# A change to a kernel

A Trainium2 kernel in raw Bass. Each change is traced through the code before it is run; then its result is given, and at the end why.

## The inputs

From the reference program:

~~~python
kernel_name = 'mk_gnn_resnorm_d4_gnn_r32_f0f7fb'
~~~

The reference program's inputs, by name, type and shape:

~~~text
x: float32 [3125, 64]
src: int32 [103125]
dst: int32 [103125]
edge_attr_3: float32 [103125, 3]
edge_attr_32: float32 [103125, 32]
edge_attr_64: float32 [103125, 64]
edge_weight: float32 [103125]
L0_gnn_w_proj: float32 [4, 64, 64]
L0_gnn_radial_score: float32 [4, 64]
L0_gnn_tangential_score: float32 [4, 64]
L0_gnn_radial_distance_scale: float32 []
L0_gnn_w_out: float32 [64, 64]
L1_gnn_w_l: float32 [3, 64, 64]
L1_gnn_b_l: float32 [3, 64]
L1_gnn_w_r: float32 [3, 64, 64]
L1_gnn_gamma: float32 [3, 64]
L1_gnn_beta: float32 [3, 64]
L1_gnn_w_res: float32 [64, 64]
L1_gnn_b_res: float32 [64]
L1_gnn_w_fc: float32 [64, 64]
L1_gnn_b_fc: float32 [64]
L2_gnn_WQ: float32 [64, 64]
L2_gnn_bQ: float32 [64]
L2_gnn_WK: float32 [64, 64]
L2_gnn_bK: float32 [64]
L2_gnn_WV: float32 [64, 64]
L2_gnn_bV: float32 [64]
L2_gnn_WO: float32 [64, 64]
L2_gnn_bO: float32 [64]
L2_gnn_We1: float32 [32, 32]
L2_gnn_be1: float32 [32]
L2_gnn_We2: float32 [32, 8]
L2_gnn_be2: float32 [8]
~~~

## The kernel

This version passes the check below. Parts that the changes do not touch are left out, as marked.

~~~python
import concourse.bass as bass
from concourse import mybir
from contextlib import ExitStack, contextmanager
F32 = mybir.dt.float32
BF16 = mybir.dt.bfloat16
F8 = mybir.dt.float8e4
F16 = mybir.dt.float16
I32 = mybir.dt.int32
ALU = mybir.AluOpType
ACT = mybir.ActivationFunctionType
AX = mybir.AxisListType.X
RMAX = bass.bass_isa.ReduceOp.max
P = 128
N, E, F = 3125, 103125, 64
NW = 25
NP = NW * P
FULLW, RESTW = N // P, N % P
H0, H2, DK = 4, 8, 8
# ... lines 19 to 22 left out
ED = 32
U = 5
TILES = -(-E // P)
TAIL0 = TILES * P - E
G = 3
TURN = 2 * G
TT = TILES + TURN
CH = -(-TT // P)
HW = 2 * NW
Q, QN = 4, 16
KEY = NW * QN
# ... lines 34 to 45 left out
MOST_EXACT = 15.0
# ... lines 47 to 86 left out
class Chain:
    def __init__(self, eng, sem, base=0):
        self.eng, self.sem, self.n, self.base = eng, sem, 0, base
    def __call__(self, ins):
        ins.then_inc(self.sem, 1)
        self.n += 1
        self.eng.wait_ge(self.sem, self.base + self.n)
# ... lines 94 to 97 left out
def node_linear(nc, ph, tag, src, weights, fin, fout, bias, dst, scale=None):
# ... lines 99 to 108 left out
            def _(pool):
                with pool.Fori(0, NW // U) as i:
                    pool.wait_ge(s_turned_ps, i + 1)
                    pool.tensor_copy(staged[:, :, :], src[:, bass.ds(i * U, U), 0:fin]).then_inc(s_staged, 1)
# ... lines 113 to 128 left out
            def _(act):
                act.sem_inc(s_turned, 1)
                act.sem_inc(s_out_ps, 1)
                with act.Fori(0, NW // U) as i:
                    act.wait_ge(s_turned_ps, i + 2)
                    act.wait_ge(s_out_ps, i + 1)
                    act.copy(turned[0:fin, :, :], turned_ps[0:fin, 0:U, :]).then_inc(s_turned, 1)
# ... lines 136 to 166 left out
def build(nc, a, out):
    with Phase(nc, "all") as whole:
# ... lines 169 to 190 left out
        over_most = sb("over_most", [P, 2])
# ... lines 192 to 205 left out
        most = sb("most", [P, H0 * H2])
# ... lines 207 to 225 left out
        def loop_windows(eng, body, before=None, after=None, again=None):
# ... lines 227 to 245 left out
                def _(sp):
                    if there:
                        sp.dma_start(spilled, kept).then_inc(s, 16)
                    else:
                        sp.dma_start(kept, spilled).then_inc(s, 16)
                    sp.wait_ge(s, 16)
            nc.all_engine_barrier()
        def node_iota(ph):
            iota = ph.sb("iota", [P, P])
            starts = ph.sb("starts", [P, NW])
            s = ph.sem("s_iota")
            with nc.Block() as block:
                @block.gpsimd
                def _(pool):
                    pool.iota(iota[:, :], [[1, P]], base=0, channel_multiplier=0,
                              allow_small_or_imprecise_dtypes=True).then_inc(s, 1)
                    pool.iota(starts[:, :], [[P, NW]], base=0, channel_multiplier=0,
                              allow_small_or_imprecise_dtypes=True).then_inc(s, 1)
                    pool.wait_ge(s, 2)
# ... lines 265 to 271 left out
                def _(sp):
                    sp.dma_start(src_i[:, :], src_kept).then_inc(s, 16)
                    sp.dma_start(dst_f[:, :], dst_kept).then_inc(s, 16)
                    sp.wait_ge(s, 32)
            nc.all_engine_barrier()
            return src_i, dst_f
        def edge_sums(ph, tag, table, weights, out, tables, iotas):
            src_i, dst_f = tables
            iota, starts = iotas
# ... lines 281 to 287 left out
            with Phase(nc, tag) as px:
                acc = px.ps("acc", [P, 2 * BANK])
                s_zero, s_used, s_idx, s_seen, s_rows, s_steps, s_ready, s_free = (
                    px.sem(n) for n in ("s_zero", "s_used", "s_idx", "s_seen", "s_rows", "s_steps", "s_ready", "s_free"))
                with nc.Block() as block:
# ... lines 293 to 304 left out
                    def _(dve):
# ... lines 306 to 308 left out
                        def body(w, t, v, end):
# ... lines 310 to 315 left out
                            dve.tensor_scalar(into[:, :], iota[:, :], rel[:, 0:1], None, ALU.is_equal).then_inc(s_steps, 1)
                            if weights is None:
                                dve.tensor_copy(values[:, 0:F], rows[:, :]).then_inc(s_steps, 1)
                            else:
                                of = weights[:, bass.ds(t, 1), :].squeeze(1)
# ... lines 321 to 347 left out
        def subtract_largest(ph, tag, scores, target, dst_f, iotas):
            iota, starts = iotas
# ... lines 350 to 356 left out
            with Phase(nc, tag) as px:
                s_steps, s_low, s_top, s_steps2, s_seen, s_matched = (
                    px.sem(n) for n in ("s_steps", "s_low", "s_top", "s_steps2", "s_seen", "s_matched"))
                def match(dve, w, t, s, n):
# ... lines 361 to 363 left out
                    dve.tensor_scalar(into[:, :], iota[:, :], rel[:, 0:1], None, ALU.is_equal).then_inc(s, 1)
                    dve.wait_ge(s, n + 1)
                with nc.Block() as block:
                    @block.gpsimd
                    def _(pool):
                        def body(w, t, v, end):
                            pool.wait_ge(s_low, v + 1)
                            pool.sem_inc(s_seen, 1)
                            pool.partition_all_reduce(tops[:, :, :].rearrange("p h n -> p (h n)"),
                                                      spread_out[:, :, :].rearrange("p h n -> p (h n)"), P, RMAX).then_inc(s_top, 1)
                        loop_windows(pool, body)
# ... lines 375 to 403 left out
        with Phase(nc, "first") as first:
# ... lines 405 to 409 left out
            with Borrowed(nc, "setup", flat) as ph:
                x_in = ph.sb("x_in", [P, NW, F])
                lens = ph.sb("lens", [P, TT])
                with Borrowed(nc, "strips", flat, ph.at) as pt:
# ... lines 414 to 419 left out
                    ramp_i = pt.sb("ramp_i", [P, HW * Q], I32)
                    strip = pt.sb("strip", [P, 4, HW * Q])
# ... lines 422 to 424 left out
                    touch = [pt.sb(f"touch{n}", [P, CH, HW * Q]) for n in range(3)]
                    reach = pt.sb("reach", [P, 2, HW * Q])
                    reach_all = pt.sb("reach_all", [P, 2, HW * Q])
# ... lines 428 to 433 left out
                    lo_i = pt.sb("lo_i", [P, HW * Q], I32)
# ... lines 435 to 440 left out
                        pt.sem(n) for n in ("s_zero", "s_ld", "s_pool", "s_ch", "s_floats", "s_turned", "s_reach", "s_all",
                                            "s_copied", "s_kept", "s_tables"))
                    def rows_of(ap):
                        return ap.rearrange("p (c i) -> p c i", i=P)
                    with nc.Block() as block:
                        @block.sync
                        def _(sp):
# ... lines 448 to 456 left out
                            with nc.allow_non_contiguous_dma("rows"):
# ... lines 458 to 465 left out
                        def _(pool):
                            step = Chain(pool, s_pool)
                            step(pool.memset(ident[:, :], 0.0))
                            step(pool.affine_select(out=ident[:, :], in_=ident[:, :], compare_op=ALU.not_equal, fill=1.0,
                                                    base=0, pattern=[[-1, P]], channel_multiplier=1))
                            step(pool.iota(ramp_i[:, :], [[QN, HW * Q]], base=0, channel_multiplier=0))
                            step(pool.tensor_copy(strip[:, 0, :], ramp_i[:, :]))
                            step(pool.iota(tile_i[:, :], [[P, CH]], base=1, channel_multiplier=1))
                            step(pool.tensor_copy(tile_f[:, 0, :], tile_i[:, :]))
                            step(pool.iota(sixes_i[:, :], [[TURN, MOST_TURNS]], base=0, channel_multiplier=0))
# ... lines 476 to 480 left out
                        def _(dve):
# ... lines 482 to 498 left out
                            def by_tile(ap):
                                return ap.unsqueeze(1).broadcast_to([P, CH, HW * Q])
                            step(dve.tensor_tensor(touch[0], over(ends[:, 0, :], HW * Q), by_tile(strip[:, 0, :]), ALU.is_ge))
                            step(dve.tensor_tensor(touch[1], over(ends[:, 1, :], HW * Q), by_tile(strip[:, 1, :]), ALU.is_le))
                            step(dve.tensor_tensor(touch[0], touch[0], touch[1], ALU.mult))
                            for n in range(2):
                                step(dve.tensor_tensor(touch[1 + n], touch[0], over(tile_f[:, n, :], HW * Q), ALU.mult))
# ... lines 506 to 523 left out
                            step(dve.tensor_reduce(half[:, 0, :], strip[:, 3, :].rearrange("p (w q) -> p w q", q=Q), AX, ALU.max))
# ... lines 525 to 528 left out
                            step(dve.tensor_reduce(win[:, 0, :], lo.rearrange("p (w q) -> p w q", q=2 * Q), AX, ALU.min))
                            step(dve.tensor_reduce(win[:, 1, :], top.rearrange("p (w q) -> p w q", q=2 * Q), AX, ALU.max))
# ... lines 531 to 547 left out
                            by_strip = lo.rearrange("p (w q) -> p w q", q=Q)
                            step(dve.tensor_tensor(by_strip, by_strip, over(half[:, 1, :], Q), ALU.min))
# ... lines 550 to 559 left out
                            los = lo_i[:, :].rearrange("p (w q) -> p q w", q=Q)
# ... lines 561 to 581 left out
                        def _(pe):
                            pe.wait_ge(s_f, 1)
                            pe.wait_ge(s_pool, 8)
                            for n in range(3):
                                for c in range(CH):
                                    last = nc.tensor.transpose(turn_ps[:, n, c * P:(c + 1) * P], row[:, n, c * P:(c + 1) * P],
                                                               ident[:, :])
                            last.then_inc(s_turned, 1)
                        @block.scalar
                        def _(act):
                            act.wait_ge(s_turned, 1)
                            act.copy(src_i[:, :], turn_ps[:, 0, 0:TT]).then_inc(s_copied, 1)
                            act.copy(dst_f[:, :], turn_ps[:, 1, 0:TT]).then_inc(s_copied, 1)
                            act.copy(lens[:, :], turn_ps[:, 2, 0:TT]).then_inc(s_copied, 1)
# ... lines 596 to 612 left out
                with nc.Block() as block:
                    @block.sync
                    def _(sp):
# ... lines 616 to 619 left out
                        with nc.allow_non_contiguous_dma("rows"):
# ... lines 621 to 624 left out
                    def _(dve):
                        step = Chain(dve, s_ch)
                        dve.wait_ge(s_ld, 96)
                        for n in range(2):
                            step(dve.tensor_tensor(prod[:, :, :], w_proj[:, :, :], score[:, n].rearrange("p (h f) -> p h f", f=F), ALU.mult))
                            step(dve.tensor_reduce(u[:, n * H0:(n + 1) * H0], prod[:, :, :], AX, ALU.add))
                        step(dve.tensor_scalar(neg_c[:, :], neg_c[:, :], -1.0, None, ALU.mult))
                        step(dve.tensor_scalar(lens[:, :], lens[:, :], neg_c[:, 0:1], None, ALU.mult))
                node_linear(nc, lambda nc, tag: Borrowed(nc, tag, flat, ph.at), "l0", x_in, u[:, :], F, A0, None, logits)
                with nc.Block() as block:
                    @block.sync
                    def _(sp):
                        sp.wait_ge(s_less, 1)
                        with nc.allow_non_contiguous_dma("table rows"):
# ... lines 639 to 645 left out
                    def _(pool):
                        pool.wait_ge(s_top, 1)
                        pool.partition_all_reduce(top_all[:, :, :].rearrange("p a n -> p (a n)"),
                                                  top[:, :, :].rearrange("p a n -> p (a n)"), P, RMAX).then_inc(s_all, 1)
# ... lines 650 to 691 left out
            with Phase(nc, "edges0") as ph:
                no_rows = ph.sb("no_rows", [P, P], F16)
                ramp = ph.sb("ramp", [P, KEY], F16)
                places = ph.sb("places", [P, P], BF16)
                nodes = ph.sb("nodes", [P, P])
                strip_key = ph.sb("strip_key", [P, Q])
                idx = ph.sb("idx", [P, 2 * TURN], I32)
                rows = ph.sb("rows", [P, 2 * TURN, ROW0])
                low = ph.sb("low", [P, 2, Q, P], BF16)
                cell = ph.sb("cell", [P, 2, Q, KEY], BF16)
# ... lines 702 to 704 left out
                hidden = ph.sb("hidden", [P, 4, P])
                bias_out = ph.sb("bias_out", [P, 4, 4 * H2])
                most_new = ph.sb("most_new", [P, 4 * H2])
                w1 = ph.sb("w1", [P, P])
                w2 = ph.sb("w2", [P, 4 * H2])
                b1 = ph.sb("b1", [P, 1])
                radial_out = ph.sb("radial_out", [P, ROW0])
                cells_ps = ph.ps("cells_ps", [P, Q, BANK])
# ... lines 713 to 717 left out
                over_bias = ph.sb("over_bias", [P, 1])
                over_now = ph.sb("over_now", [P, 2])
# ... lines 720 to 722 left out
                s_w, s_zero, s_iota, s_strip, s_idx, s_seen, s_fro, s_into, s_half, s_landed = (
                    ph.sem(n) for n in ("s_w", "s_zero", "s_iota", "s_strip", "s_idx", "s_seen", "s_one_hots", "s_into",
                                        "s_half_done", "s_landed"))
                s_attr, s_attr_ps, s_attr_t, s_hid_ps, s_hid, s_bias_ps, s_bias, s_most, s_bias_st = (
                    ph.sem(n) for n in ("s_attr", "s_attr_ps", "s_attr_t", "s_hidden_ps", "s_hidden", "s_bias_ps", "s_bias",
                                        "s_most", "s_bias_stored"))
                s_evac, s_radial, s_radial_st, s_seen_act = (
# ... lines 730 to 766 stand in the diff
                    return bias_kept[first_row, :].rearrange("(s p j) h -> p s (j h)", p=P, j=4)
                with nc.Block() as block:
# ... lines 769 to 774 stand in the diff
                                pool.wait_ge(s_half, 4 * i + g + 1)
                                pool.sem_inc(s_seen, 1)
                                for j in range(G):
                                    n = G * g + j
                                    pool.indirect_dma_start(rows[:, n, :], None, table0,
                                                            bass.IndirectOffsetOnAxis(ap=idx[:, n:n + 1], axis=0)).then_inc(s_rows[g], 16)
                    @block.sync
# ... lines 782 to 787 stand in the diff
                                sp.sem_inc(s_landed, 1)
                    @block.vector
                    def _(dve):
# ... lines 791 to 796 stand in the diff
                            dve.tensor_reduce(tans[:, col, :].squeeze(1), tan_ps[:, 0:3 * TAN].rearrange("p (n c) -> p c n", n=3), AX,
                                              ALU.add).then_inc(s_tan_read, 1)
                        def read_over(n, other):
                            dve.wait_ge(s_over, n + 1)
                            dve.sem_inc(s_seen_dve, 1)
                            dve.tensor_tensor(over_most[:, other:other + 1], over_most[:, other:other + 1], over_now[:, other:other + 1],
                                              ALU.max).then_inc(s_over_read, 1)
                        dve.sem_inc(s_into, 1)
                        with dve.Fori(0, NW) as w:
                            for side in range(2):
                                hw = dve.snap(2 * w + side)
# ... lines 808 to 817 left out
                                if side == 0:
                                    dve.tensor_scalar(nodes[:, :], nodes[:, :], float(P), None, ALU.add).then_inc(s_strip, 1)
                                dve.tensor_scalar(strip_key[:, :], strip_key[:, :], float(Q * KEY), None, ALU.add).then_inc(s_strip, 1)
                                dve.wait_ge(s_strip, 3 * w + 2 + side)
                                dve.sem_inc(s_seen_dve, 1)
                                with dve.Fori(cum, end) as v:
                                    done = dve.snap(v - cum)
                                    here = dve.snap(rlo + TURN * done)
                                    base = least(dve, here, TILES)
# ... lines 827 to 829 left out
                                    tiles = [[in_range(dve.snap(lo[q] + 2 * done + h), 0, TT - 1, "strips stay within the tiles") for q in range(Q)]
                                             for h in range(2)]
                                    at_once(dve, base, base_next, slot_next, *tiles[0], *tiles[1])
                                    for h in range(2):
# ... lines 834 to 838 left out
                                        for q in range(Q):
                                            dve.tensor_scalar(low[:, h, q, :], places[:, :], src_low[:, bass.ds(tile[q], 1)], None, ALU.is_equal)
                                            last = dve.tensor_scalar(cell[:, h, q, :], ramp[:, :], strip_key[:, q:q + 1],
                                                                     key[:, bass.ds(tile[q], 1)], ALU.add, ALU.is_equal)
                                        last.then_inc(s_fro, 1)
                                        for j in range(G):
                                            t = dve.snap(base + h * G + j)
                                            last = dve.tensor_scalar(into_w[:, h, j, :], nodes[:, :], dst_f[:, bass.ds(t, 1)],
                                                                     weight[:, bass.ds(t, 1)], ALU.is_equal, ALU.mult)
                                        last.then_inc(s_into, 1)
                                dve.wait_ge(s_bias, 2 * w + side + 1)
                                dve.tensor_reduce(most_new[:, :], bias_out[:, :, :].rearrange("p s c -> p c s"), AX, ALU.max).then_inc(s_most, 1)
                                dve.wait_ge(s_most, 2 * w + side + 1)
# ... lines 852 to 861 stand in the diff
                            dve.wait_ge(s_most, HW + b + 1)
                            dve.tensor_tensor(most[:, :], most[:, :], most_new[:, :], ALU.max).then_inc(s_most_all, 1)
                        dve.wait_ge(s_most_all, HW + 3)
                    @block.tensor
                    def _(pe):
# ... lines 867 to 877 left out
                        def to_hidden(m):
                            pe.wait_ge(s_attr_t, m + 2)
                            pe.wait_ge(s_hid, m + 1)
                            nc.tensor.matmul(hidden_ps[:, :, :], w1[:, :], attr_t[:, :, :], start=True, stop=True).then_inc(s_hid_ps, 1)
                        def to_bias(m):
                            pe.wait_ge(s_hid, m + 1)
                            pe.wait_ge(s_bias, m + 1)
                            for s in range(4):
                                last = nc.tensor.matmul(bias_ps[:, s, 0:4 * H2], hidden[:, s, :], w2[:, :], start=True, stop=True)
                            last.then_inc(s_bias_ps, 1)
                        def tan(n, side, blocks):
                            pe.wait_ge(s_tan_read, n + 1)
                            if side == 0:
                                pe.wait_ge(s_kept, 32 * blocks + 32)
                            pe.sem_inc(s_seen_pe, 1)
                            for c in range(NW):
                                last = nc.tensor.matmul(tan_ps[:, 0:3 * TAN], last_count[:, c, :],
# ... lines 895 to 900 stand in the diff
                                hw = pe.snap(2 * w + side)
                                cum, end = turn_range(pe, bass.ds(hw, 1))
                                turn_attr(2 * w + side)
                                pe.wait_ge(s_evac, 2 * w + side + 1)
                                for q in range(Q):
                                    nc.tensor.matmul(cells_ps[:, q, 0:KEY], no_rows[:, :], ramp[:, :], start=True, stop=True)
                                if side == 0:
                                    pe.wait_ge(s_radial, w + 1)
                                    nc.tensor.matmul(radial_ps[:, 0:ROW0], no_rows[:, :], ramp[:, 0:ROW0], start=True, stop=True)
                                with pe.Fori(cum, end) as v:
                                    slot = pe.snap((v & 1) * TURN)
                                    for h in range(2):
                                        pe.wait_ge(s_fro, 2 * v + h + 1)
                                        for q in range(Q):
                                            nc.tensor.matmul(cells_ps[:, q, 0:KEY], low[:, h, q, :], cell[:, h, q, :], start=False, stop=True,
# ... lines 916 to 920 left out
                                                                    rows[:, bass.ds(slot + h * G + j, 1), :].squeeze(1),
                                                                    start=False, stop=True, skip_group_check=True)
                                        last.then_inc(s_half, 1)
# ... lines 924 to 936 stand in the diff
                        act.sem_inc(s_attr_t, 1)
                        act.sem_inc(s_bias, 1)
                        def load_attr(first_edge):
# ... lines 940 to 943 left out
                        def silu(m):
                            act.wait_ge(s_hid_ps, m + 1)
                            act.wait_ge(s_bias_ps, m + 1)
                            act.activation(hidden[:, :, :], hidden_ps[:, :, :], ACT.Silu, bias=b1[:, 0:1]).then_inc(s_hid, 1)
                        def keep_bias(m, first_row):
                            act.wait_ge(s_bias_ps, m + 1)
                            act.wait_ge(s_most, m + 1)
                            act.wait_ge(s_bias_st, 16 * m + 16)
                            act.copy(bias_out[:, :, :], bias_ps[:, :, 0:4 * H2]).then_inc(s_bias, 1)
# ... lines 953 to 958 stand in the diff
                        act.sem_inc(s_over, 1)
                        with act.Fori(0, NW) as w:
                            for side in range(2):
                                hw = act.snap(2 * w + side)
                                cum, end = turn_range(act, bass.ds(hw, 1))
                                keep_attr(2 * w + side)
                                load_attr(bass.ds(least(act, act.snap((hw + 1) * BATCH), E - BATCH), BATCH))
                                act.wait_ge(s_half, 2 * end + 4)
                                if side == 0:
                                    act.wait_ge(s_kept, 32 * w + 32)
                                act.sem_inc(s_seen_fp8, 1)
                                mine = this_count[:, :, side * HALF:(side + 1) * HALF]
                                act.copy(mine.rearrange("p c (q d) -> p q c d", d=QN),
                                         cells_ps[:, :, 0:KEY].rearrange("p q (c d) -> p q c d", d=QN), saturate=True).then_inc(s_evac, 1)
                                if side == 1:
# ... lines 974 to 977 left out
                                silu(2 * w + side)
                                keep_bias(2 * w + side, bass.ds(hw * BATCH, BATCH))
                                act.wait_ge(s_evac, 2 * w + side + 2)
                                act.wait_ge(s_over_read, 2 * w + side + 1)
                                act.sem_inc(s_seen_fp8, 1)
                                act.activation(over_by[:, :, :], mine, ACT.Relu, bias=over_bias[:, 0:1],
                                               accum_out=over_now[:, side:side + 1]).then_inc(s_over, 1)
                                if side == 1:
# ... lines 986 to 991 left out
                        keep_bias(HW, slice(HW * BATCH, HW * BATCH + BATCH))
                        keep_bias(HW + 1, slice(BATCH + E - BATCH, BATCH + E))
                        act.wait_ge(s_bias_st, 16 * (HW + 3))
                        act.dma_start(bias_kept[BATCH + (TILES - 1) * P:BATCH + TILES * P, :].rearrange("(p j) h -> p (j h)", j=4),
                                      bias_out[3 * P // 4:P, 3, :]).then_inc(s_bias_st, 16)
# ... lines 997 to 1016 left out
        with Phase(nc, "heads") as first:
            mean = first.sb("mean", [P, NW, F])
            w_out = first.sb("w_out", [F, F])
            with Phase(nc, "heads0") as ph:
# ... lines 1021 to 1039 left out
                s_ld, s_w, s_zero, s_ch, s_msg, s_mps, s_msg_t, s_mean, s_mean_sb, s_clean, s_tps, s_y_t, s_lin, s_xn, s_var, s_rstd = (
# ... lines 1041 to 1046 left out
                def blocks(g):
                    return slice(g * U, (g + 1) * U)
                with nc.Block() as block:
                    @block.sync
                    def _(sp):
                        with nc.allow_non_contiguous_dma("rows"):
                            sp.dma_start(x[:, 0:FULLW, :], by_node(a["x"][0:FULLW * P])).then_inc(s_ld, 16)
                            for g in range(GR):
# ... lines 1055 to 1058 left out
                                if g == 0:
# ... lines 1060 to 1062 left out
                                    sp.dma_start(w_heads[:, :, :], wh).then_inc(s_w, 16)
                                    sp.dma_start(w_out[:, :], a["L0_gnn_w_out"]).then_inc(s_w, 16)
                    @block.gpsimd
                    def _(pool):
                        pool.memset(minus_half[:, :], -0.5).then_inc(s_init, 1)
                        pool.tensor_copy(ident16[:, :], ident[:, :]).then_inc(s_init, 1)
                        pool.wait_ge(s_init, 2)
                        pool.wait_ge(s_deg, 1)
                        pool.partition_all_reduce(deg_top[:, 1:2], deg_top[:, 0:1], P, RMAX).then_inc(s_deg_all, 1)
                        for g in range(GR):
                            rstd_group(pool, st, g, s_var, s_rstd)
# ... lines 1074 to 1096 left out
                    def _(pe):
# ... lines 1098 to 1104 left out
                        def means(g):
# ... lines 1106 to 1108 left out
                            else:
                                pe.wait_ge(s_w, 32)
# ... lines 1111 to 1137 left out
                    def _(dve):
                        step = Chain(dve, s_ch)
                        dve.memset(x[:, NW - 1, :], 0.0).then_inc(s_zero, 1)
                        dve.tensor_reduce(deg_top[:, 0:1], over_most[:, :], AX, ALU.max).then_inc(s_deg, 1)
# ... lines 1142 to 1197 left out
            def exact_first_layer():
                with Borrowed(nc, "exact0", flat) as ph:
# ... lines 1200 to 1214 left out
                    with nc.Block() as block:
                        @block.sync
                        def _(sp):
                            sp.wait_ge(s_zero, 1)
                            with nc.allow_non_contiguous_dma("single edges"):
# ... lines 1220 to 1254 left out
                    with nc.Block() as block:
                        @block.vector
                        def _(dve):
                            dve.tensor_scalar(score[:, :, :], score[:, :, :], 0.0, None, ALU.min).then_inc(s_neg, 1)
                        @block.scalar
                        def _(act):
                            act.wait_ge(s_neg, 1)
                            act.activation(score[:, :, :], score[:, :, :], ACT.Exp).then_inc(s_exp, 1)
                    edge_sums(ph, "sums0", a["x"], score, sums, tables, iotas)
                    with nc.Block() as block:
                        @block.vector
                        def _(dve):
# ... lines 1267 to 1271 left out
                            for k in range(A0):
                                part = sums[:, :, k * F:(k + 1) * F]
                                step(dve.tensor_tensor(part, part, over(den[:, :, k], F), ALU.mult))
# ... lines 1275 to 1278 left out
                            for k in range(H0):
                                part = sums[:, :, k * F:(k + 1) * F]
                                step(dve.tensor_tensor(part, part, twice[:, :, :], ALU.subtract))
# ... lines 1282 to 1284 left out
                    with nc.Block() as block:
                        @block.vector
                        def _(dve):
                            dve.tensor_tensor(mean[:, :, :], mean[:, :, :], part_mean[:, :, :], ALU.add).then_inc(s_ch3, 1)
                            dve.wait_ge(s_ch3, 1)
                    nc.all_engine_barrier()
                    counts_to_dram(ph, False)
            with nc.If(nc.values_load(flags[0:1, 0:1], min_val=0, max_val=1) > 0):
                nc.all_engine_barrier()
                with Phase(nc, "again") as ph:
                    s_zero, s_ld = ph.sem("s_zero"), ph.sem("s_ld")
                    with nc.Block() as block:
                        @block.vector
                        def _(dve):
                            dve.memset(x[:, NW - 1, :], 0.0).then_inc(s_zero, 1)
                        @block.sync
                        def _(sp):
                            sp.wait_ge(s_zero, 1)
                            with nc.allow_non_contiguous_dma("rows"):
                                sp.dma_start(x[:, 0:FULLW, :], by_node(a["x"][0:FULLW * P])).then_inc(s_ld, 16)
                                sp.dma_start(x[0:RESTW, FULLW, :], a["x"][FULLW * P:N]).then_inc(s_ld, 16)
                            sp.wait_ge(s_ld, 32)
                exact_first_layer()
                nc.all_engine_barrier()
                with Borrowed(nc, "nodes0", flat, COUNTS) as ph:
# ... lines 1310 to 1312 left out
                    with nc.Block() as block:
                        @block.vector
                        def _(dve):
                            step = Chain(dve, s_ch2)
                            step(dve.tensor_tensor(tmp[:, :, :], mean[:, :, :], mean[:, :, :], ALU.is_equal))
                            step(dve.memset(y[:, :, :], 0.0))
                            step(dve.copy_predicated(y[:, :, :], tmp[:, :, :].bitcast(I32), mean[:, :, :]))
                            step(dve.tensor_scalar(mean[:, :, :], y[:, :, :], 3.4028234e38, -3.4028234e38, ALU.min, ALU.max))
                    node_linear(nc, lambda nc, tag: Borrowed(nc, tag, flat, ph.at), "out0", mean, w_out[:, :], F, F, None, y)
                    norm = Norm(ph, "norm", stat, minus_half)
                    with nc.Block() as block:
                        @block.gpsimd
                        def _(pool):
                            norm.on_gpsimd(pool)
                        @block.vector
                        def _(dve):
                            step = Chain(dve, s_ch3)
                            step(dve.scalar_tensor_tensor(y[:, :, :], x[:, :, :], 2.0, y[:, :, :], ALU.mult, ALU.add))
                            norm.on_vector(step, dve, y[:, :, :], x[:, :, :], tmp[:, :, :])
# ... lines 1332 to 1334 left out
        def sum_over_edges(tag, h, dst, start):
            with Borrowed(nc, tag, flat, start) as ph:
                tables, iotas = edge_tables(ph), node_iota(ph)
                s_st = ph.sem("s_st")
                with nc.Block() as block:
                    @block.sync
                    def _(sp):
                        with nc.allow_non_contiguous_dma("table rows"):
                            sp.dma_start(by_node(table_h), h).then_inc(s_st, 16)
                        sp.wait_ge(s_st, 16)
# ... lines 1345 to 1347 left out
        def wipe_counts(ph):
            s_wiped = ph.sem("s_wiped")
            with nc.Block() as block:
                @block.vector
                def _(dve):
                    dve.memset(flat[:, :], 0.0).then_inc(s_wiped, 1)
                    dve.wait_ge(s_wiped, 1)
# ... lines 1355 to 1372 left out
        def slow_rounds(q3, norms):
            with Borrowed(nc, "slow", flat) as ph:
# ... lines 1375 to 1383 left out
                part = ph.sb("part", [P, NW, F])
# ... lines 1385 to 1401 left out
                    def _(dve):
                        step = Chain(dve, s_ch)
                        dve.wait_ge(s_ld, 16 * 16)
                        step(dve.tensor_scalar(inv_deg[:, :], deg[:, :], 1.0, None, ALU.max))
                        step(dve.reciprocal(inv_deg[:, :], inv_deg[:, :]))
                        step(dve.tensor_scalar(stat[:, 0, :], deg[:, :], 1.0, None, ALU.min))
                        step(dve.tensor_tensor(inv_deg[:, :], inv_deg[:, :], stat[:, 0, :], ALU.mult))
                        step(dve.tensor_copy(h_in, x[:, :, :]))
# ... lines 1410 to 1414 left out
                        def _(dve):
                            step = Chain(dve, s_ch)
                            step(dve.tensor_tensor(cat[:, :, 0:F], cat[:, :, 0:F], over(inv_deg[:, :], F), ALU.mult))
# ... lines 1418 to 1422 left out
                        def _(pool):
                            norm.on_gpsimd(pool)
                        @block.vector
                        def _(dve):
                            def each(n):
                                return vecs[:, n, :].unsqueeze(1).broadcast_to([P, NW, F])
                            step = Chain(dve, s_ch)
                            norm.on_vector(step, dve, y[:, :, :], y[:, :, :], tmp[:, :, :])
                            step(dve.tensor_tensor(y[:, :, :], y[:, :, :], each(3 + r), ALU.mult))
                            step(dve.tensor_tensor(y[:, :, :], y[:, :, :], each(6 + r), ALU.add))
                            step(dve.tensor_scalar(y[:, :, :], y[:, :, :], 0.0, None, ALU.max))
# ... lines 1434 to 1440 left out
                        def _(dve):
                            step = Chain(dve, s_ch)
                            step(dve.tensor_tensor(h_in, y[:, :, :], residual, ALU.add))
# ... lines 1444 to 1448 left out
                    def _(pool):
                        norm.on_gpsimd(pool)
                    @block.vector
                    def _(dve):
                        step = Chain(dve, s_ch)
                        step(dve.tensor_tensor(y[:, :, :], y[:, :, :], x[:, :, :], ALU.add))
                        norm.on_vector(step, dve, y[:, :, :], x[:, :, :], tmp[:, :, :])
# ... lines 1456 to 1461 left out
                    def _(sp):
                        with nc.allow_non_contiguous_dma("table rows"):
                            sp.dma_start(by_node(table_kv), kv[:, :, :]).then_inc(s_st, 16)
                            sp.wait_ge(s_q, 1)
                            sp.dma_start(by_node(table_q), y[:, :, :]).then_inc(s_st, 16)
                        sp.wait_ge(s_st, 32)
# ... lines 1468 to 1478 left out
        with Phase(nc, "attention") as layer:
# ... lines 1480 to 1583 left out
                    def _(pool):
                        pool.memset(q3[:, NW, :, :], 0.0).then_inc(s_init, 1)
                        pool.memset(half[:, :], 0.5).then_inc(s_init, 1)
                        for e in range(LR + GR):
                            rstd_group(pool, st, e, s_var, s_rstd)
# ... lines 1589 to 1739 left out
                    def _(pool):
                        pool.wait_ge(s_top, 1)
                        pool.partition_all_reduce(top_all[:, :], top[:, :], P, RMAX).then_inc(s_all, 1)
                        pool.wait_ge(s_bound, 1)
                        pool.tensor_tensor(bound[:, :], bound[:, :], half[:, :], ALU.pow).then_inc(s_root, 1)
# ... lines 1745 to 1757 left out
            def attend(tag, clamped):
                with Phase(nc, tag) as ph:
# ... lines 1760 to 1762 left out
                    nodes = ph.sb("nodes", [P, P])
# ... lines 1764 to 1792 left out
                    with nc.Block() as block:
                        @block.gpsimd
                        def _(pool):
                            pool.iota(nodes[:, :], [[1, P]], base=0, channel_multiplier=0,
                                      allow_small_or_imprecise_dtypes=True).then_inc(s_init, 1)
                            pool.iota(starts[:, :], [[P, NW + 1]], base=0, channel_multiplier=0,
                                      allow_small_or_imprecise_dtypes=True).then_inc(s_init, 1)
# ... lines 1800 to 1810 left out
                        def _(sp):
                            sp.dma_start(src_i[:, :], src_kept).then_inc(s_ld, 16)
                            sp.dma_start(dst_f[:, :], dst_kept).then_inc(s_ld, 16)
                            with sp.Fori(0, NW) as w:
                                cum, end, hw = of_window(sp, w)
                                rlo = sp.snap(load_word(sp, 2, bass.ds(hw, 1)) >> TILE_BIT)
                                with sp.Fori(cum, end) as v:
                                    for g in range(4):
                                        if g % 2 == 0:
                                            base = least(sp, sp.snap(rlo + 2 * TURN * (v - cum) + g * G), TILES)
# ... lines 1821 to 1835 left out
                        def _(dve):
# ... lines 1837 to 1841 left out
                            def next_idx(base, g):
                                dve.tensor_copy(idx[:, g * G:(g + 1) * G], src_i[:, bass.ds(base + (g % 2) * G, G)]).then_inc(s_idx, 1)
# ... lines 1844 to 2038 left out
                        def _(dve):
                            dve.memset(lift[:, :], 0.0).then_inc(s_zero, 1)
                        @block.sync
                        def _(sp):
                            with nc.allow_non_contiguous_dma("rows"):
                                for t0 in range(0, TT, TT // 4):
                                    sp.dma_start(bias_kept[BATCH + t0 * P:BATCH + (t0 + TT // 4) * P, :].rearrange("(t p) h -> p t h", p=P),
                                                 bias[:, t0:t0 + TT // 4, :]).then_inc(s_new, 16)
                            sp.wait_ge(s_new, 64)
# ... lines 2048 to 2056 left out
                    def _(pool):
                        pool.wait_ge(s_low, 1)
                        pool.partition_all_reduce(low[:, 1:2], low[:, 0:1], P, RMAX).then_inc(s_all, 1)
                    @block.vector
                    def _(dve):
                        step = Chain(dve, s_ch)
                        step(dve.tensor_scalar(seen[:, :, :], attn[:, :, F:F + H2], SMALLEST, None, ALU.is_lt))
                        step(dve.tensor_tensor(seen[:, :, :], seen[:, :, :], over(deg[:, :], H2), ALU.mult))
                        dve.tensor_reduce(low[:, 0:1], seen[:, :, :].rearrange("p w h -> p (w h)"), AX, ALU.max).then_inc(s_low, 1)
                        dve.wait_ge(s_all, 1)
                        step(dve.tensor_scalar(low[:, 2:3], low[:, 1:2], 0.0, None, ALU.is_gt))
                        step(dve.tensor_copy(flags[:, 2:3], low[:, 2:3]))
# ... lines 2069 to 2075 left out
            with Phase(nc, "last") as ph:
# ... lines 2077 to 2097 left out
                with nc.Block() as block:
# ... lines 2099 to 2113 left out
                    def _(act):
                        for g in range(GR):
                            act.wait_ge(s_tps, g + 1)
                            if g:
                                act.wait_ge(s_lin, g)
                            act.copy(turned[0:F, :, :], turned_ps[0:F, 0:U, :]).then_inc(s_turned, 1)
# ... lines 2120 to 2162 left out
                    def _(dve):
                        step = Chain(dve, s_ch)
                        def shares(g):
                            bs = slice(g * U, (g + 1) * U)
                            part = attn[:, bs, 0:F].rearrange("p u (h d) -> p u h d", d=DK)
                            step(dve.tensor_scalar(rden[:, :, :], attn[:, bs, F:F + H2], TINY, None, ALU.max))
                            step(dve.reciprocal(rden[:, :, :], rden[:, :, :]))
                            dve.tensor_tensor(part, part, rden[:, :, :].unsqueeze(3).broadcast_to([P, U, H2, DK]), ALU.mult).then_inc(s_attn, 1)
# ... lines 2171 to 2208 left out
                            def _(pool):
                                norm.on_gpsimd(pool)
                            @block.vector
                            def _(dve):
                                step = Chain(dve, s_ch2)
                                step(dve.tensor_tensor(total[:, :, :], total[:, :, :], extra[:, :, :], ALU.add))
                                norm.on_vector(step, dve, total[:, :, :], total[:, :, :], square[:, :, :])
                                dve.sem_inc(s_res, 1)
                            @block.sync
                            def _(sp):
                                sp.wait_ge(s_res, 1)
                                with nc.allow_non_contiguous_dma("rows"):
                                    sp.dma_start(by_node(out[0:FULLW * P]), total[:, 0:FULLW, :]).then_inc(s_again, 16)
                                    sp.dma_start(out[FULLW * P:N], total[0:RESTW, FULLW, :]).then_inc(s_again, 16)
                                sp.wait_ge(s_again, 32)
# ... lines 2224 to 2244 left out
~~~

## The check

Each version is built for the chip and then run in the instruction-level simulator with its race detector on. The run must end, and the outputs must be finite and agree with the reference within bounds. A version can fail by a data race, a semaphore race, a deadlock, NaN or inf, wrong values, a read of memory that it has not written, or a refusal by the build. The simulator fills memory that was never written with NaN and refuses most reads of bytes that still belong to an earlier tile.

## Change 1, to the kernel above

~~~diff
--- before.py
+++ after.py
@@ -730,37 +730,6 @@
                     ph.sem(n) for n in ("s_cells_read", "s_radial_read", "s_radial_stored", "s_seen_act"))
                 s_seen_dve, s_most_all = ph.sem("s_seen_dve"), ph.sem("s_most_all")
                 s_rows = [ph.sem(f"s_rows{g}") for g in range(4)]
-                with nc.Block() as block:
-                    @block.gpsimd
-                    def _(pool):
-                        pool.memset(w1[:, :], 0.0).then_inc(s_zero, 1)
-                        pool.memset(w2[:, :], 0.0).then_inc(s_zero, 1)
-                        pool.memset(hidden[:, :, :], 0.0).then_inc(s_zero, 1)
-                        pool.memset(bias_out[:, :, :], 0.0).then_inc(s_zero, 1)
-                        pool.memset(most[:, :], 0.0).then_inc(s_zero, 1)
-                        pool.memset(no_rows[:, :], 0.0).then_inc(s_zero, 1)
-                        pool.iota(ramp[:, :], [[1, KEY]], base=0, channel_multiplier=0,
-                                  allow_small_or_imprecise_dtypes=True).then_inc(s_zero, 1)
-                        pool.iota(places[:, :], [[1, P]], base=0, channel_multiplier=0,
-                                  allow_small_or_imprecise_dtypes=True).then_inc(s_zero, 1)
-                        pool.iota(nodes[:, :], [[1, P]], base=-P, channel_multiplier=0,
-                                  allow_small_or_imprecise_dtypes=True).then_inc(s_zero, 1)
-                        pool.iota(strip_key[:, :], [[KEY, Q]], base=-Q * KEY, channel_multiplier=0,
-                                  allow_small_or_imprecise_dtypes=True).then_inc(s_zero, 1)
-                        pool.memset(over_bias[:, :], -MOST_EXACT).then_inc(s_zero, 1)
-                        pool.memset(over_now[:, :], 0.0).then_inc(s_zero, 1)
-                        pool.memset(over_most[:, :], 0.0).then_inc(s_zero, 1)
-                        pool.wait_ge(s_zero, 13)
-                    @block.sync
-                    def _(sp):
-                        sp.wait_ge(s_zero, 2)
-                        with nc.allow_non_contiguous_dma("weights"):
-                            for k in range(4):
-                                part = slice(k * ED, (k + 1) * ED)
-                                sp.dma_start(w1[part, part], a["L2_gnn_We1"]).then_inc(s_w, 16)
-                                sp.dma_start(w2[part, k * H2:(k + 1) * H2], a["L2_gnn_We2"]).then_inc(s_w, 16)
-                                sp.dma_start(b1[part, :], a["L2_gnn_be1"].rearrange("(f a) -> f a", a=1)).then_inc(s_w, 16)
-                        sp.wait_ge(s_w, 16 * 12)
                 def attr_rows(first_edge):
                     return a["edge_attr_32"][first_edge, :].rearrange("(s p j) f -> p s (j f)", p=P, j=4)
                 def bias_rows(first_row):
@@ -769,6 +738,14 @@
                     @block.gpsimd
                     def _(pool):
                         pairs = in_range(load_word(pool, 0, slice(HW, HW + 1)), 1, NW * TILES, "half of all turns")
+                        pool.iota(places[:, :], [[1, P]], base=0, channel_multiplier=0,
+                                  allow_small_or_imprecise_dtypes=True).then_inc(s_iota, 1)
+                        pool.iota(ramp[:, :], [[1, KEY]], base=0, channel_multiplier=0,
+                                  allow_small_or_imprecise_dtypes=True).then_inc(s_iota, 1)
+                        pool.iota(strip_key[:, :], [[KEY, Q]], base=-Q * KEY, channel_multiplier=0,
+                                  allow_small_or_imprecise_dtypes=True).then_inc(s_iota, 1)
+                        pool.iota(nodes[:, :], [[1, P]], base=-P, channel_multiplier=0,
+                                  allow_small_or_imprecise_dtypes=True).then_inc(s_iota, 1)
                         with pool.Fori(0, pairs) as i:
                             for g in range(4):
                                 pool.wait_ge(s_idx, 4 * i + g + 1)
@@ -782,6 +759,13 @@
                     def _(sp):
                         pairs = in_range(load_word(sp, 0, slice(HW, HW + 1)), 1, NW * TILES, "half of all turns")
                         sp.sem_inc(s_landed, 4)
+                        sp.wait_ge(s_zero, 2)
+                        with nc.allow_non_contiguous_dma("weights"):
+                            for k in range(4):
+                                part = slice(k * ED, (k + 1) * ED)
+                                sp.dma_start(w1[part, part], a["L2_gnn_We1"]).then_inc(s_w, 16)
+                                sp.dma_start(w2[part, k * H2:(k + 1) * H2], a["L2_gnn_We2"]).then_inc(s_w, 16)
+                                sp.dma_start(b1[part, :], a["L2_gnn_be1"].rearrange("(f a) -> f a", a=1)).then_inc(s_w, 16)
                         with sp.Fori(0, pairs) as i:
                             for g in range(4):
                                 sp.wait_ge(s_rows[g], 16 * G * i + 16 * G)
@@ -791,6 +775,11 @@
                         first_base = in_range(dve.snap(load_word(dve, 2, slice(0, 1)) >> TILE_BIT), 0, TILES, "first tile")
                         for h in range(2):
                             dve.tensor_copy(idx[:, h * G:(h + 1) * G], src_i[:, bass.ds(first_base + h * G, G)]).then_inc(s_idx, 1)
+                        for of in (w1[:, :], w2[:, :], no_rows[:, :], over_now[:, :], over_most[:, :], hidden[:, :, :], bias_out[:, :, :], most[:, :]):
+                            dve.memset(of, 0.0).then_inc(s_zero, 1)
+                        dve.memset(over_bias[:, :], -MOST_EXACT).then_inc(s_zero, 1)
+                        dve.wait_ge(s_zero, 9)
+                        dve.wait_ge(s_iota, 4)
                         def read_tan(n, col):
                             dve.wait_ge(s_tan, n + 1)
                             dve.sem_inc(s_seen_dve, 1)
@@ -852,10 +841,11 @@
                                 dve.tensor_tensor(most[:, :], most[:, :], most_new[:, :], ALU.max).then_inc(s_most_all, 1)
                                 read_tan(2 * w + side, bass.ds(hw, 1))
                                 read_over(2 * w + side, 1 - side)
-                        for n in range(HW, HW + 3):
-                            read_tan(n, slice(n, n + 1))
+                        read_tan(HW, slice(HW, HW + 1))
                         read_over(HW, 1)
                         for b in range(3):
+                            if b:
+                                read_tan(HW + b, slice(HW + b, HW + b + 1))
                             dve.wait_ge(s_bias, HW + 1 + b)
                             dve.wait_ge(s_most_all, HW + b)
                             dve.tensor_reduce(most_new[:, :], bias_out[:, :, :].rearrange("p s c -> p c s"), AX, ALU.max).then_inc(s_most, 1)
@@ -895,6 +885,9 @@
                                                         parts0[:, side * NW + c, :, :].rearrange("p k f -> p (k f)"),
                                                         start=(c == 0), stop=(c == NW - 1))
                             last.then_inc(s_tan, 1)
+                        pe.wait_ge(s_zero, 9)
+                        pe.wait_ge(s_iota, 4)
+                        pe.wait_ge(s_w, 16 * 12)
                         nc.tensor.matmul(tan_ps[:, 0:3 * TAN], no_rows[:, :], ramp[:, 0:3 * TAN], start=True, stop=True).then_inc(s_tan, 1)
                         with pe.Fori(0, NW) as w:
                             for side in range(2):
@@ -924,13 +917,13 @@
                                 to_hidden(2 * w + side)
                                 to_bias(2 * w + side)
                                 tan(2 * w + side, side, w)
-                        for side in range(2):
-                            tan(HW + side, side, NW)
                         turn_attr(HW)
                         to_hidden(HW)
                         to_bias(HW)
+                        tan(HW, 0, NW)
                         pe.wait_ge(s_bias, HW + 2)
                         to_bias(HW + 1)
+                        tan(HW + 1, 1, NW)
                     @block.scalar
                     def _(act):
                         act.preload_act_table(ACT.Silu)
@@ -953,6 +946,8 @@
                             act.wait_ge(s_bias, m + 2)
                             act.dma_start(bias_rows(first_row), bias_out[:, :, :]).then_inc(s_bias_st, 16)
                         load_attr(slice(0, BATCH))
+                        act.wait_ge(s_zero, 9)
+                        act.wait_ge(s_w, 16 * 12)
                         act.sem_inc(s_bias_st, 16)
                         act.sem_inc(s_radial_st, 16)
                         act.sem_inc(s_kept, 32)
~~~

### Trace

**Step 1. The diff, in order.**
- Hunk 1 removes a whole Block. It held eight Pool zero memsets (`w1`, `w2`, `hidden`, `bias_out`, `most`, `no_rows`, `over_now`, `over_most`), the `over_bias` memset, four iotas, `pool.wait_ge(s_zero, 13)`, and twelve weight DMAs with `sp.wait_ge(s_w, 16 * 12)`.
- Hunk 2 puts the four iotas on Pool in the main Block, counted on `s_iota`.
- Hunk 3 puts the twelve DMAs on SP after `sp.wait_ge(s_zero, 2)`, with no final wait there.
- Hunk 4 puts nine memsets on DVE after the first `idx` copies, then `wait_ge(s_zero, 9)` and `wait_ge(s_iota, 4)`.
- Hunk 5 moves `read_tan(HW+1)` and `read_tan(HW+2)` into the tail loop over `b`.
- Hunk 6 adds PE waits on `s_zero` 9, `s_iota` 4 and `s_w` 192.
- Hunk 7 moves `tan(HW)` behind `to_bias(HW)` and `tan(HW+1)` behind `to_bias(HW+1)`.
- Hunk 8 adds ACT waits on `s_zero` 9 and `s_w` 192 after the first `load_attr`.

**Step 2. Is every old initial write still present?** Old: 8 zero memsets, 4 iotas and 1 over_bias memset, 13 in all. New tuple: w1, w2, no_rows, over_now, over_most, hidden, bias_out, most = 8, then over_bias = 9, which equals the waited constant. The iotas are places, ramp, strip_key, nodes = 4, with the same bases (`-Q * KEY`, `-P`). All thirteen remain. VectorE writing zeros to SBUF in fp32 and fp16 is legal, and no operand is in PSUM.

**Step 3. Can `sp.wait_ge(s_zero, 2)` pass before `w1` and `w2` are zero?** Only DVE increments `s_zero` in the printed lines. Its queue is strict FIFO, by the Trainium skill's PSUM page, and the increment rides on each memset. The first two tuple entries are `w1[:, :], w2[:, :]`, so value 2 means those two are done. The diagonal-block DMAs then overwrite zeros. `b1` has no memset to race with.

**Step 4. Who reads the weights, and after what?** `s_w` receives 12 × 16 = 192. With several DMAs on one semaphore, an intermediate value would prove nothing, as the Trainium skill's DMA page warns. The waits are for the full total, which is sound. The PE readers of `w1` and `w2` (`to_hidden`, `to_bias`) follow `pe.wait_ge(s_w, 16 * 12)`. The ACT reader of `b1` (`silu`) follows its own wait. SP, DVE and Pool read none of the three, so the missing SP wait leaves no reader uncovered.

**Step 5. The iota buffers.** `nodes`, `places`, `strip_key` and `ramp` are read or updated by DVE in the loop, after `dve.wait_ge(s_iota, 4)`. PE reads `ramp` in the first tan matmul, with `no_rows`, after waits on both semaphores. The four iotas write disjoint buffers, so Pool needs no wait between them. Of the SBUF buffers, Pool's own loop touches only `idx` and `rows`. `s_iota` is declared in this phase. No other printed line of the phase increments it; part of the phase is left out.

**Step 6. The memset buffers across engines.**
- `hidden`: ACT writes it in `silu(0)` and PE reads it in `to_bias(0)`. Both come after `s_zero` 9.
- `bias_out`: ACT copies into it after `s_zero` 9. DVE's first `tensor_reduce` follows DVE's own wait. The early `act.sem_inc(s_bias, 1)` may therefore precede the memset without letting a reader through.
- `over_bias` and `over_now`: the ACT activation reads and writes them after the wait. `read_over(0, 1)` reads column 1, zeroed on DVE and waited for.
- `over_most` and `most`: DVE only in this phase. Same-engine visibility is not free after a DVE write, and `dve.wait_ge(s_zero, 9)` supplies it.
- `no_rows`: PE only, covered.

**Step 7. Does anything run early now that the Block boundary is gone?** `load_attr(slice(0, BATCH))` on ACT precedes the new waits, but fetches edge attributes, none of which the removed Block wrote. The `idx` copies read `src_i`, also untouched by it. The old Block's completion was visible to PE with no PE wait, so a Block's end synchronises the engines. The preceding Block is partly in lines 639 to 645 and 650 to 691, left out, and its own final waits cannot be checked.

**Step 8. Does the startup contain a cycle?** SP waits for DVE's memsets. DVE waits for its own memsets and Pool's iotas. PE waits for DVE, Pool and SP, and ACT for DVE and SP. Pool issues its iotas after a `load_word` and before any `s_idx` wait. DVE's memsets wait for no engine. The chain is acyclic.

**Step 9. The tan counts, first trips.** The zero matmul sets `s_tan` to 1. `read_tan(0)` waits for 1 and makes `s_tan_read` 1, and `tan(0)` waits for 1 and makes `s_tan` 2. At a middle trip n = 24, the read waits for 25, and `tan(24)` waits for `s_tan_read` 25 and sets 26. In the last loop trip n = 49, `tan(49)` sets `s_tan` to 51.

**Step 10. The tail with HW = 50.** Is there a circular wait now that reads and bias reductions interleave?
- DVE: `read_tan(50)` needs `s_tan` 51, already present, and sets `s_tan_read` 51. `read_over(50, 1)` needs `s_over` 51: the initial 1 plus 50.
- PE: `to_bias(50)` needs `s_bias` 51 from `keep_bias(49)`, inside the ACT loop, whose `s_most` 50 came from DVE's loop.
- DVE b=0: waits `s_bias` 51 and sets `s_most` 51.
- PE: `tan(50, 0, 25)` needs `s_tan_read` 51 and `s_kept` 32·25+32 = 832. The increments of `s_kept` are partly in left-out lines, but the required value is the old one. It sets `s_tan` 52.
- ACT: `keep_bias(50)` needs `s_bias_ps` 51 and `s_most` 51, and gives `s_bias` 52.
- DVE b=1: `read_tan(51)` needs 52 and sets 52, then the reduce after `s_bias` 52 sets `s_most` 52.
- PE: `to_bias(51)` after `s_bias` 52, then `tan(51)` after `s_tan_read` 52, giving `s_tan` 53.
- DVE b=2: `read_tan(52)` needs 53, then waits `s_bias` 53 from `keep_bias(51)`, which needs `s_bias_ps` 52 and `s_most` 52.
Every wait names an event already issued or reachable. Each side's order agrees, and the chain drains.

**Step 11. Could the moved tan matmuls collide in PSUM?** The bank layout, lines 713 to 717, is left out. The new tail repeats the loop's order: `to_hidden`, `to_bias`, `tan`, with ACT reading the bias results while `tan` runs. A tan/bias collision would have the same form as one inside the loop. `tan_ps` itself stays guarded by `s_tan` and `s_tan_read`. Columns 50, 51 and 52 of `tans` receive the same matmuls as before.

**Step 12. End of the Block.** `read_tan(52)` precedes the final reduce on DVE's FIFO, and `s_most_all` 53 is waited for after that, so the last `tans` write is complete too.

**Step 13. Weighing.** No printed fault was found. The riskiest new access is PE's and ACT's read of DMA-loaded weights in the same Block, closed by their waits for `s_w` 192. Next is the tan interleave, closed by the counts of step 10. What remains is in hidden lines: the preceding Block's final waits, the PSUM layout, and any other use of `s_iota`. The forecast is a pass.

Verdict before the run: it passes the check (chance of passing: 90 in 100).

### Result

The version passed the check. It also gave the right result on a Trainium2 chip.

## Why change 1 passed

A near version deadlocked:

~~~text
DeadlockException: Deadlock detected!
simulate(): machine quiescent with 5 timeline(s) still parked — deadlock:
  Core 0: DVE waits for PE, PE waits for ACT, ACT waits for DVE.
  The program has branches, so an instruction said to be still to come may never run.
  Core 0: DVE is stuck at I-1385 (EventSemaphore, just before kernel.py:786): edges0_s_tan (Sem102) is 52 and must be >= 53. PE I-1833 (Matmult, kernel.py:883) would add 1, but comes 30 instructions after I-1802, where PE is stuck.
[cut]
~~~

From that version to this one:

~~~diff
--- before.py
+++ after.py
@@ -842,8 +842,9 @@
                                 read_tan(2 * w + side, bass.ds(hw, 1))
                                 read_over(2 * w + side, 1 - side)
-                        for n in range(HW, HW + 3):
-                            read_tan(n, slice(n, n + 1))
+                        read_tan(HW, slice(HW, HW + 1))
                         read_over(HW, 1)
                         for b in range(3):
+                            if b:
+                                read_tan(HW + b, slice(HW + b, HW + b + 1))
                             dve.wait_ge(s_bias, HW + 1 + b)
                             dve.wait_ge(s_most_all, HW + b)
~~~

The place most easily broken is the tail, where tan and bias now alternate on PE. In the near version DVE ran `for n in range(HW, HW + 3): read_tan(n, ...)` before any bias reduction. With HW = 50, `read_tan(52)` needs `s_tan` 53. The message shows DVE stuck on exactly that, with `s_tan` at 52. The missing increment is that of `tan(HW + 1, 1, NW)`, which stands on PE behind `pe.wait_ge(s_bias, HW + 2)`, the likely place where PE is stuck. `s_bias` 52 comes from ACT's `keep_bias(HW, ...)`, which needs `s_most` 51. That comes from DVE's reduction at b = 0, behind the stuck read. This matches the printed cycle DVE, PE, ACT.

Here only `read_tan(HW, slice(HW, HW + 1))` precedes the loop, and it needs `s_tan` 51. The line `if b:` puts `read_tan(51)` and `read_tan(52)` after the reduction at b = 0, so `s_most` reaches 51, `s_bias` 52, and PE can issue `tan(51)`.

The rule comes from the code's queue order and the message: an in-order engine must not wait for a count whose producer depends on that engine's later instruction.

The trace in hindsight. The forecast was right. Step 10 decided it: it recounted the tail wait by wait, and its values (`s_tan` 51, 52, 53; `s_most` 51; `s_bias` 51, 52, 53; `s_kept` 832) recount correctly. Step 6 is incomplete on `hidden`: by the waits in `silu` and `to_bias`, `to_bias(0)` precedes `silu(0)` and so reads the zeros of the memset; its protecting wait, `s_zero` 9, is still right. Step 13 ranked the weight reads above the interleave, where the near version broke. Step 7 inferred that a Block's end synchronises engines. Step 11 rested on the left-out bank layout. The pass settles for the simulator, on these inputs, the doubts about the preceding Block, PSUM layout and `s_iota`; the chip run gave right results.

To carry over. When one engine's final work is reordered in a hand-synchronised kernel, write out the last trips of every engine's queue with semaphore values, and check that each wait's producer does not depend on an instruction still behind that wait.
